# Rework of the last block's tail: join order, sums, roots, residuals and statistics shared over the engines, and the final stores

A Trainium2 kernel in raw Bass, reviewed for correctness before it was run.

## The reference

~~~python
import numpy as np
import jax
import jax.numpy as jnp
def _softmax(x, axis=-1):
    return jax.nn.softmax(x, axis=axis)
def _gelu(x):
    return jax.nn.gelu(x, approximate=True)
def _silu(x):
    return jax.nn.silu(x)
def _sigmoid(x):
    return jax.nn.sigmoid(x)
def _layernorm(x, axis=-1, eps=1e-05):
    m = jnp.mean(x, axis=axis, keepdims=True)
    v = jnp.var(x, axis=axis, keepdims=True)
    return (x - m) / jnp.sqrt(v + eps)
def _scatter_add(tgt, idx, src, axis=0):
    return tgt.at[idx].add(src)
def _segment_sum(src, seg, n):
    return jax.ops.segment_sum(src, seg, n)
kernel_name = 'mk_seq_postln_d1_jaxref_r2_eff1e5'
def setup_inputs(seed: int=0):
    np.random.seed(seed)
    _w = jnp.asarray
    def _L0_attn_setup():
        import jax, jax.numpy as jnp
        import numpy as np
        import math
        NUM_RFS = 512
        DIM = 512
        OUT_DIM = 512
        B, S = (4, 1024)
        def _rfs(xw, ab, AB, gs):
            dot_products = jnp.einsum('...d,rd->...r', xw, ab[:, None] * gs)
            correction = (0.5 * jnp.sum(xw * xw, axis=-1))[..., None] * (ab * ab)
            return 1.0 / math.sqrt(NUM_RFS) * AB * jnp.exp(dot_products - correction)
        key = jax.random.key(seed)
        k1, k2, k3, k4 = jax.random.split(key, 4)
        x = jax.random.normal(k1, (B, S, DIM), dtype=jnp.float32) * 0.03
        input_weights = jax.random.normal(k2, (OUT_DIM, DIM), dtype=jnp.float32) * 0.03
        xis = jax.random.uniform(k3, (NUM_RFS,), dtype=jnp.float32) * 0.5
        proj_matrix = jax.random.normal(k4, (NUM_RFS, DIM), dtype=jnp.float32)
        return {'x': x, 'input_weights': input_weights, 'xis': xis, 'proj_matrix': proj_matrix}
    _L0_attn_in = _L0_attn_setup()
    def _L0_ffn_setup():
        import jax, jax.numpy as jnp
        import numpy as np
        INPUT_SIZE = 512
        OUTPUT_SIZE = 512
        key = jax.random.key(seed)
        kx, kt, kp, ktn, kpn = jax.random.split(key, 5)
        x = jax.random.normal(kx, (8, 1024, INPUT_SIZE), dtype=jnp.float32)
        theta = jax.random.normal(kt, (INPUT_SIZE, OUTPUT_SIZE), dtype=jnp.float32) * 0.02
        phi = jax.random.normal(kp, (INPUT_SIZE, OUTPUT_SIZE), dtype=jnp.float32) * 0.02
        theta_noise = jax.random.normal(ktn, (INPUT_SIZE, OUTPUT_SIZE), dtype=jnp.float32) * 0.01
        phi_noise = jax.random.normal(kpn, (INPUT_SIZE, OUTPUT_SIZE), dtype=jnp.float32) * 0.01
        return {'x': x, 'theta': theta, 'phi': phi, 'theta_noise': theta_noise, 'phi_noise': phi_noise}
    _L0_ffn_in = _L0_ffn_setup()
    _d = {'L0_attn_x': _L0_attn_in['x'], 'L0_attn_input_weights': _L0_attn_in['input_weights'], 'L0_attn_xis': _L0_attn_in['xis'], 'L0_attn_proj_matrix': _L0_attn_in['proj_matrix'], 'L0_ffn_theta': _L0_ffn_in['theta'], 'L0_ffn_phi': _L0_ffn_in['phi'], 'L0_ffn_theta_noise': _L0_ffn_in['theta_noise'], 'L0_ffn_phi_noise': _L0_ffn_in['phi_noise']}
    _x0 = _d['L0_attn_x']
    _d['L0_attn_x'] = jax.random.normal(jax.random.fold_in(jax.random.key(seed), 1), (4, 2048, 512), dtype=_x0.dtype)
    del _x0
    return _d
def reference(L0_attn_x, L0_attn_input_weights, L0_attn_xis, L0_attn_proj_matrix, L0_ffn_theta, L0_ffn_phi, L0_ffn_theta_noise, L0_ffn_phi_noise):
    def _L0_attn_ref(x, input_weights, xis, proj_matrix):
        import jax, jax.numpy as jnp
        import numpy as np
        import math
        NUM_RFS = 512
        DIM = 512
        OUT_DIM = 512
        B, S = (4, 1024)
        def _rfs(xw, ab, AB, gs):
            dot_products = jnp.einsum('...d,rd->...r', xw, ab[:, None] * gs)
            correction = (0.5 * jnp.sum(xw * xw, axis=-1))[..., None] * (ab * ab)
            return 1.0 / math.sqrt(NUM_RFS) * AB * jnp.exp(dot_products - correction)
        ab = xis
        AB = jnp.exp(xis)
        weights = _rfs(input_weights, ab, AB, proj_matrix)
        feats = _rfs(x, ab, AB, proj_matrix)
        return jnp.einsum('bsr,or->bso', feats, weights)
    def _L0_ffn_ref(x, theta, phi, theta_noise, phi_noise):
        import jax, jax.numpy as jnp
        import numpy as np
        INPUT_SIZE = 512
        OUTPUT_SIZE = 512
        real = jnp.einsum('bti,io->bto', x, jnp.cos(theta + theta_noise))
        imag = jnp.einsum('bti,io->bto', x, jnp.sin(phi + phi_noise))
        return jnp.sqrt(real * real + imag * imag)
    x = L0_attn_x
    x = _layernorm(x + _L0_attn_ref(x, L0_attn_input_weights, L0_attn_xis, L0_attn_proj_matrix), axis=-1)
    x = _layernorm(x + _L0_ffn_ref(x, L0_ffn_theta, L0_ffn_phi, L0_ffn_theta_noise, L0_ffn_phi_noise), axis=-1)
    return x
_drawn_inputs = setup_inputs
def setup_inputs(seed=0):
    import zlib
    import numpy as np
    out = dict(_drawn_inputs(seed))
    spreads = {}
    factors = {'L0_ffn_theta': 8.0, 'L0_ffn_theta_noise': 8.0}
    for name, (base, spread) in spreads.items():
        noise = np.random.default_rng([zlib.crc32(name.encode()), seed]).standard_normal(out[name].shape)
        drawn = base * np.exp(spread * noise) if base else spread * noise
        out[name] = jnp.asarray(drawn.astype(out[name].dtype))
    for name, factor in factors.items():
        out[name] = (out[name] * factor).astype(out[name].dtype)
    return out
~~~

## The kernel before

This version passed the check below.

Parts that the change does not touch are left out, as marked.

~~~python
from contextlib import ExitStack
import numpy as np
import concourse.bass as bass
from concourse import mybir
P = 128
ALU = mybir.AluOpType
ACT = mybir.ActivationFunctionType
F32 = mybir.dt.float32
F32R = mybir.dt.float32r
EPS = 1e-5
TWO_PI_A = 6.28125
TWO_PI_B = float(np.float32(2 * np.pi - TWO_PI_A))
ROUNDER = 1.5 * 2.0**23
PI_INSIDE = float(np.nextafter(np.float32(np.pi), np.float32(0)))
HALF_PI = float(np.float32(np.pi / 2))
def build(nc, xT, x, wT, xis, gsT, theta, phi, theta_noise, phi_noise, out):
    T, D = x.shape
    R = gsT.shape[1]
    O = wT.shape[1]
    B = 512
    NB = T // B
    C = D // P
    H = C // 2
    Q = H * P
# ... lines 25 to 29 left out
    turned_dram = [nc.dram_tensor(f"turned_pair_{p}", (2 * D, P), F32, kind="Internal").ap() for p in range(2)]
    norms_dram = [nc.dram_tensor(f"token_norms_{k}", (B,), F32, kind="Internal").ap() for k in range(2)]
    with ExitStack() as ctx:
        sb = lambda name, shape, dt=F32: ctx.enter_context(nc.sbuf_tensor(name, shape, dt))
        def sb_two_views(name, shape):
            with nc.sbuf_tensor(f"plain_{name}", shape, F32) as plain:
                pass
            return sb(name, shape, F32R), plain
        bank = lambda name: ctx.enter_context(nc.psum_tensor(name, [P, 512], F32))
        sem = lambda name: ctx.enter_context(nc.semaphore(name))
# ... lines 40 to 82 left out
        AB = sb("AB", [P, C])
# ... lines 84 to 98 left out
        eps = sb("eps", [P, C])
        ident = sb("ident", [P, P])
        ones = sb("ones", [P, P])
        project_ps = [bank(f"project_ps{k}") for k in range(2)]
        turn_ps = [bank(f"turn_ps{k}") for k in range(2)]
        token_ps = [bank(f"token_ps{k}") for k in range(4)]
        xis_loaded = sem("xis_loaded")
        gs_loaded = [sem(f"gs_loaded_{c}") for c in range(C)]
        wT_loaded = [sem(f"wT_loaded_{c}") for c in range(C)]
        theta_loaded = [sem(f"theta_loaded_{c}") for c in range(C)]
        noise_added = [sem(f"noise_added_{k}") for k in range(2 * C)]
        phi_loaded = [sem(f"phi_loaded_{c}") for c in range(C)]
        xT_loaded = sem("xT_loaded")
        x_loaded = [sem("x_loaded_even"), sem("x_loaded_odd")]
        norms_stored, norms_loaded = sem("norms_stored"), sem("norms_loaded")
        out_stored = [sem("out_stored_0"), sem("out_stored_1")]
        ones_made, squares_made = sem("ones_made"), sem("squares_made")
        squares_summed, block_squares_summed = sem("squares_summed"), sem("block_squares_summed")
        norm_done, norm_copied = sem("norm_done"), sem("norm_copied")
        ident_made, exponent_set, half_ab_made = sem("ident_made"), sem("exponent_set"), sem("half_ab_made")
        gs_hi_made, gs_lo_made = sem("gs_hi_made"), sem("gs_lo_made")
        wT_hi_made, wT_lo_made = sem("wT_hi_made"), sem("wT_lo_made")
        AB_made, W_scale_made = sem("AB_made"), sem("W_scale_made")
        W_hi_made, W_made = sem("W_hi_made"), sem("W_made")
        trig_step, turns_made = sem("trig_step"), sem("turns_made")
        angle_step, angle_made = sem("angle_step"), sem("angle_made")
        sine_made = sem("sine_made")
        cos_made, sin_made = sem("cos_made"), sem("sin_made")
        sums_made, sums_hi_made, T_made = sem("sums_made"), sem("sums_hi_made"), sem("T_made")
        halves_hi_made, halves_lo_made = sem("halves_hi_made"), sem("halves_lo_made")
        half_sums_made, half_sums_hi_made = sem("half_sums_made"), sem("half_sums_hi_made")
# ... lines 130 to 132 left out
        halves_landed = [sem(f"halves_landed_{p}") for p in range(2)]
        quarter_done, first_copied, joined = sem("quarter_done"), sem("first_copied"), sem("joined")
        neg_mean2_made, shift2_made, damp_made = sem("neg_mean2_made"), sem("shift2_made"), sem("damp_made")
        chunk_sums_made, mean_done, mean_copied = sem("chunk_sums_made"), sem("mean_done"), sem("mean_copied")
        centred, centred_hi_made, centred_lo_made = sem("centred"), sem("centred_hi_made"), sem("centred_lo_made")
        sumsq_done = sem("sumsq_done")
        columns_cleared, norms_turned = sem("columns_cleared"), sem("norms_turned")
        xT_hi_made, xT_lo_made = sem("xT_hi_made"), sem("xT_lo_made")
        project_done, expo_made, exp_done, F_made = sem("project_done"), sem("expo_made"), sem("exp_done"), sem("F_made")
        mix_done, y_made, stats_made, mv_made = sem("mix_done"), sem("y_made"), sem("stats_made"), sem("mv_made")
        var_made, rstd_made, z_made = sem("var_made"), sem("rstd_made"), sem("z_made")
        turn_done, zT_hi_made, zT_made = sem("turn_done"), sem("zT_hi_made"), sem("zT_made")
        phase_done, square_done, sum_made, mag_made = sem("phase_done"), sem("square_done"), sem("sum_made"), sem("mag_made")
        y2_made, stats2_made, mv2_made = sem("y2_made"), sem("stats2_made"), sem("mv2_made")
        var2_made, rstd2_made, out_made = sem("var2_made"), sem("rstd2_made"), sem("out_made")
        last_residual_made, last_out_made = sem("last_residual_made"), sem("last_out_made")
        WARM_UP = 8
        TURN_CREDIT = 2
        SQUARE_CREDIT = 2 * C
        STORE_CREDIT = 16
        PHASE_ORDER = [(j, part) for j in range(C) for part in range(2)]
        PHASE_ORDER_FIRST = [(j, part) for part in range(2) for j in range(C)]
        PLAIN = 2
        QUARTER_ORDER = ["M1", "M6", "M7", "M5", "M2", "M4", "M3"]
        QUARTER_ORDER_LAST = ["M1", "M4", "M2", "M6", "M7", "M5", "M3"]
        QUARTERS = len(QUARTER_ORDER)
        JOIN_ORDER = ["U", "V", "C22", "W", "C11", "C21", "C12"]
        JOIN_ORDER_LAST = ["U", "C11", "V", "C22", "C21", "W", "C12"]
        JOINS = len(JOIN_ORDER)
        JOIN_CREDIT = 3
        MOVED = NB - 1 - PLAIN
        HALF_SUMS = ["S1", "S2", "S3", "S4"]
        QUARTER_SUMS = ["T1", "T4", "T3", "T2"]
        SUMS_ORDER = ["T1", "T3", "T2", "T4"]
        def joins_done(b, p, order, *names):
            return 2 * JOINS * (b - PLAIN) + JOINS * p + JOIN_CREDIT + max(order.index(name) for name in names) + 1
        NORMS_ON_PE = 2
        norm_ps = [turn_ps[1], token_ps[0]]
        FIRST_EXPONENTS = [(0, 0), (0, 1), (0, 2), (1, 0), (0, 3), (1, 1), (1, 2), (1, 3)]
        first_phase_ps = [token_ps, turn_ps + project_ps]
        wide_project_ps = project_ps + turn_ps
        QUARTER_PS = [
            {"M1": m1, "M6": token_ps[1], "M7": token_ps[2], "M5": token_ps[3], "M2": project_ps[0], "M4": project_ps[1], "M3": turn_ps[0]}
            for m1 in (token_ps[0], turn_ps[1])
        ]
        QUARTER_PS_LAST = {"M1": token_ps[0], "M6": token_ps[1], "M7": token_ps[2], "M5": token_ps[3],
# ... lines 179 to 181 left out
        def _(sp):
# ... lines 183 to 193 left out
            def load_phi(c):
                sp.dma_start(phi_angle[:, c, :], by_chunk(phi)[:, c, :]).then_inc(phi_loaded[c], 16)
            def store_out(b, j):
                sp.wait_ge(out_made, C * b + j + 1)
                sp.dma_start(out_tiles[b][j], o_tile[:, j % 2, :]).then_inc(out_stored[j % 2], 16)
            def store_squares(b, p):
                sp.wait_ge(squares_turned, 2 * (b - PLAIN) + p + 1)
                rows = turned_dram[p].rearrange("(k r) (a t) -> a r k t", r=32, t=32)
                for a in range(P // 32):
                    src = turned_squares[p][32 * a:32 * a + 32].rearrange("r i (k t) -> r (i k) t", t=32)
                    sp.dma_start(rows[a], src).then_inc(squares_stored[p], 16)
            def fetch_halves(b, p):
                sp.wait_ge(squares_stored[p], 64 * (b - PLAIN + 1))
                first, second = turned_dram[p].rearrange("(i c q) n -> i q c n", i=2, q=P)
                place = lambda lo, hi: zT_raw[:, p, lo * Q:hi * Q].rearrange("q (c n) -> q c n", n=P)
# ... lines 209 to 249 left out
                    fetch_norms(b + 3, 1 - slot)
            step(0, 0, True, first=True)
            sp.wait_ge(y_made, C * 2)
            sp.dma_start(x_tok[:, 1], x_blocks[3]).then_inc(x_loaded[1], 16)
            sp.wait_ge(project_done, C * 4)
            sp.dma_start(xT_raw[:, :, :], xT_blocks[3]).then_inc(xT_loaded, 16)
            for j in range(C):
                store_out(0, j)
            store_norms(4, 0)
            fetch_norms(4, 0)
            with sp.Fori(1, NB // 2 - 1) as pair:
                for slot in range(2):
                    step(pair * 2 + slot, slot, True, moved=True)
            for slot in range(2):
                step(NB - 2 + slot, slot, False, moved=(slot == 0))
            store_out(NB - 1, 0)
            store_out(NB - 1, 1)
            for i in range(2):
                sp.wait_ge(last_out_made, i + 1)
                sp.dma_start(out_tiles[NB - 1][2 + i], z[:, i, :]).then_inc(out_stored[i], 16)
            for k in range(2):
                sp.wait_ge(out_stored[k], STORE_CREDIT + 16 * NB * C // 2)
        @block.gpsimd
        def _(pool):
            pool.memset(norm_col[:, :, :], 0.0).then_inc(columns_cleared, 1)
            pool.memset(neg_half[:, :], -0.5).then_inc(exponent_set, 1)
            pool.memset(eps[:, :], EPS).then_inc(exponent_set, 1)
            pool.memset(minus_one[:, :], -1.0).then_inc(exponent_set, 1)
            pool.memset(ones[:, :], 1.0).then_inc(ones_made, 1)
            pool.memset(ident[:, :], 0.0).then_inc(ident_made, 1)
            pool.wait_ge(ident_made, 1)
            pool.affine_select(out=ident[:, :], in_=ident[:, :], compare_op=ALU.not_equal, fill=1.0,
                               base=0, pattern=[[-1, P]], channel_multiplier=1).then_inc(ident_made, 1)
            for c in range(C):
                pool.wait_ge(wT_hi_made, c + 1)
                pool.tensor_tensor(turned(zT_lo, c), z[:, c, :], turned(zT_hi, c).bitcast(F32), ALU.subtract).then_inc(wT_lo_made, 1)
            def add_noise(buf, c, noise, loaded, n):
# ... lines 287 to 308 left out
            for c in range(C):
                add_noise(phi_angle, c, phi_noise, phi_loaded, C)
            def inverse_root(b, j, mv_ready, moments, shift, shifted, shifted_made, root, root_made):
                n = C * b + j + 1
                pool.wait_ge(mv_ready, n)
                pool.tensor_tensor(shifted[:, j:j + 1], moments[:, j, 1:2], shift, ALU.add).then_inc(shifted_made, 1)
                pool.wait_ge(shifted_made, n)
                pool.tensor_tensor(root[:, j:j + 1], shifted[:, j:j + 1], neg_half[:, 0:1], ALU.pow).then_inc(root_made, 1)
            def root1(b, j):
                inverse_root(b, j, mv_made, mv, eps[:, 0:1], var_eps, var_made, rstd, rstd_made)
            def root2(b, j, shift):
                inverse_root(b, j, mv2_made, mv2, shift, var_eps2, var2_made, rstd2, rstd2_made)
            def make_damp(b):
                pool.wait_ge(mv_made, C * (b + 1))
                pool.tensor_tensor(damp[:, :], mv[:, :, 1], eps[:, :], ALU.add).then_inc(damp_made, 1)
# ... lines 324 to 331 left out
            def centre(k, raw, parts_made):
                pool.wait_ge(parts_made, C)
                pool.wait_ge(mean_copied, k + 1)
                for c in range(C):
                    pool.tensor_tensor(raw[:, c, :], raw[:, c, :], column_means[k], ALU.subtract).then_inc(centred, 1)
            def pair_sum(b, p):
                pool.wait_ge(square_done, 2 * C * b + C * p + C + SQUARE_CREDIT)
                pool.tensor_tensor(parts[:, p, :, 0, :], parts[:, p, :, 0, :], parts[:, p, :, 1, :], ALU.add).then_inc(sum_made, 2)
            def pair_residual2(b, p):
                pool.wait_ge(mag_made, C * b + 2 * p + 2)
                pool.tensor_tensor(parts[:, p, :, 0, :], z[:, 2 * p:2 * p + 2, :], parts[:, p, :, 0, :], ALU.add).then_inc(y2_made, 2)
            def pair_scale2(b, p):
                n = C * b + 2 * p + 2
                both = slice(2 * p, 2 * p + 2)
                pool.wait_ge(mv2_made, n)
                pool.wait_ge(damp_made, 2 * b)
                pool.tensor_tensor(var_eps2[:, both], mv2[:, both, 1], damp[:, both], ALU.add).then_inc(var2_made, 2)
                pool.tensor_tensor(neg_mean2[:, both], mv2[:, both, 0], minus_one[:, :], ALU.mult).then_inc(neg_mean2_made, 2)
                pool.wait_ge(var2_made, n)
                pool.tensor_tensor(rstd2[:, both], var_eps2[:, both], neg_half[:, :], ALU.pow).then_inc(rstd2_made, 2)
                pool.wait_ge(rstd2_made, n)
                pool.wait_ge(neg_mean2_made, n - C)
                pool.tensor_tensor(shift2[:, both], neg_mean2[:, both], rstd2[:, both], ALU.mult).then_inc(shift2_made, 2)
            pool.wait_ge(exponent_set, 3)
            root1(0, 0)
# ... lines 357 to 363 left out
            sum_chunks(1, phi_turns)
            centre(0, theta_turns, cos_made)
            centre(1, phi_turns, sin_made)
            for j in range(C):
                root2(0, j, eps[:, 0:1])
            make_damp(1)
            pair_sum(1, 0)
            pair_residual2(1, 0)
            def step(b):
                pair_sum(b - 1, 1)
                pair_scale2(b - 1, 0)
                pair_scale2(b - 1, 1)
                make_damp(b)
                pair_sum(b, 0)
                pair_residual2(b, 0)
            with pool.Fori(PLAIN, NB) as b:
                step(b)
            pool.wait_ge(square_done, 2 * C * NB + SQUARE_CREDIT - 1)
            pool.tensor_tensor(parts[:, 1, 1, 0, :], parts[:, 1, 1, 0, :], parts[:, 1, 1, 1, :], ALU.add).then_inc(sum_made, 1)
            pool.wait_ge(mag_made, C * NB - 1)
            pool.tensor_tensor(parts[:, 1, 1, 0, :], z[:, 3, :], parts[:, 1, 1, 0, :], ALU.add).then_inc(last_residual_made, 1)
            pair_scale2(NB - 1, 0)
            root2(NB - 1, 2, damp[:, 2:3])
            root2(NB - 1, 3, damp[:, 3:4])
        @block.scalar
        def _(act):
            act.sem_inc(square_done, SQUARE_CREDIT)
            def sum_square(q, j, slot, k):
                n = C * (q - NORMS_ON_PE) + j
                if not (isinstance(q, int) and n == 0):
                    act.wait_ge(sumsq_done, n)
                nc.scalar.activation(unused[:, :], x_tok[:, slot, j, :], ACT.Square,
                                     accum_out=norm_col[:, k, j:j + 1]).then_inc(sumsq_done, 1)
            def square_columns(q, c, src):
                nc.scalar.activation(squares[q][c], src[:, c, :], ACT.Square).then_inc(squares_made, 1)
            def copy_norms(q):
                act.wait_ge(norm_done, q + 1)
# ... lines 401 to 451 left out
            def first_step():
# ... lines 453 to 455 left out
                def square(j, part):
                    act.wait_ge(phase_done, PHASE_ORDER_FIRST.index((j, part)) + 1)
                    nc.scalar.activation((re2_first, im2_first)[part][:, j, :], first_phase_ps[part][j][:, :],
                                         ACT.Square).then_inc(square_done, 1)
                def magnitude(j):
                    act.wait_ge(sum_made, j + 1)
                    nc.scalar.activation(mag_first[:, j, :], re2_first[:, j, :], ACT.Sqrt).then_inc(mag_made, 1)
                round_turned(0)
                cosine(0)
# ... lines 465 to 496 left out
                magnitude(3)
            def pair_roots(b, p):
                act.wait_ge(sum_made, C * b + 2 * p + 2)
                nc.scalar.activation(parts[:, p, :, 0, :], parts[:, p, :, 0, :], ACT.Sqrt).then_inc(mag_made, 2)
            def norm2(b, j):
                p, i = j // 2, j % 2
                act.wait_ge(shift2_made, C * (b - 1) + j + 1)
                act.wait_ge(out_stored[i], 32 * b + 16 * p + STORE_CREDIT)
                nc.scalar.activation(o_tile[:, i, :], parts[:, p, i, 0, :], ACT.Identity, scale=rstd2[:, j:j + 1],
                                     bias=shift2[:, j:j + 1]).then_inc(out_made, 1)
            def second_step():
                b = 1
# ... lines 509 to 530 left out
                def square(j, part):
                    use = 2 * j + part
                    if j >= 2:
                        act.wait_ge(out_made, 2 * part + (j - 2) + 1)
                    act.wait_ge(phase_done, 2 * C * b + use + 1)
                    nc.scalar.activation(parts[:, j // 2, j % 2, part, :], token_ps[use % 4][:, :],
                                         ACT.Square).then_inc(square_done, 1)
                def round_sums(name):
                    k = QUARTER_SUMS.index(name)
# ... lines 540 to 563 left out
            def step(b, pair, slot, more, ahead):
# ... lines 565 to 570 left out
                def round_first(p):
                    act.wait_ge(turn_done, C * PLAIN + 2 * p + 1)
                    nc.scalar.activation(zT_hi[:, p, 0:2 * Q], turn_ps[0][:, :], ACT.Copy).then_inc(halves_hi_made, 1)
                def round_second(p):
                    act.wait_ge(turn_done, C * PLAIN + 2 * p + 2)
                    nc.scalar.activation(zT_raw[:, p, 6 * Q:7 * Q], turn_ps[1][:, 0:Q], ACT.Copy).then_inc(halves_hi_made, 1)
                    nc.scalar.activation(zT_hi[:, p, 2 * Q:3 * Q], turn_ps[1][:, Q:2 * Q], ACT.Copy).then_inc(halves_hi_made, 1)
# ... lines 578 to 581 left out
                def copy_first(p):
                    act.wait_ge(quarter_done, 2 * QUARTERS * s + QUARTERS * p + order.index("M1") + 1)
                    from_bank = (QUARTER_PS[p] if more else QUARTER_PS_LAST)["M1"]
                    nc.scalar.activation(parts[:, p, 0, 0, :], from_bank[:, :], ACT.Copy).then_inc(first_copied, 1)
                def square_tile(p, i):
                    act.wait_ge(joined, joins_done(b, p, join_order, *(("C11", "C12"), ("C21", "C22"))[i]))
                    nc.scalar.activation(parts[:, p, i, :, :], parts[:, p, i, :, :], ACT.Square).then_inc(square_done, 2)
                def load_table(function):
                    nc.scalar.activation(table_sink[:, :], ab[:, 0:1], function)
# ... lines 591 to 606 left out
                    load_table(ACT.Sqrt)
                    if ahead:
                        act.wait_ge(x_loaded[slot], 16 * (pair + 2))
                        for j in range(C):
                            sum_square(b + 3, j, slot, 1 - slot)
                        act.wait_ge(xT_loaded, 16 * (b + 3))
                        round_columns(0)
                        round_columns(1)
                    copy_first(1)
                    square_tile(0, 1)
                    square_tile(0, 0)
                    pair_roots(b, 0)
                    square_tile(1, 1)
                    square_tile(1, 0)
                    return
                round_first(0)
                round_second(0)
                copy_first(0)
                round_half_sums(0)
                norm2(b - 1, 2)
                norm2(b - 1, 3)
                round_first(1)
                round_second(1)
                round_half_sums(1)
                square_tile(0, 1)
                copy_first(1)
                square_tile(0, 0)
                pair_roots(b, 0)
                def square_part(name, i, part):
                    act.wait_ge(joined, joins_done(b, 1, join_order, name))
                    nc.scalar.activation(parts[:, 1, i, part, :], parts[:, 1, i, part, :], ACT.Square).then_inc(square_done, 1)
                square_part("C11", 0, 0)
                square_part("C22", 1, 1)
                square_part("C21", 1, 0)
                square_part("C12", 0, 1)
            first_step()
            second_step()
            with act.Fori(1, NB // 2 - 1) as pair:
                for slot in range(2):
                    step(pair * 2 + slot, pair, slot, True, True)
            step(NB - 2, NB // 2 - 1, 0, True, False)
            step(NB - 1, NB // 2 - 1, 1, False, False)
            for n, i in enumerate((1, 0)):
                act.wait_ge(sum_made, C * NB - 1 + n)
                nc.scalar.activation(parts[:, 1, i, 0, :], parts[:, 1, i, 0, :], ACT.Sqrt).then_inc(mag_made, 1)
            norm2(NB - 1, 0)
            norm2(NB - 1, 1)
        @block.tensor
        def _(pe):
            pe.sem_inc(joined, JOIN_CREDIT)
            def project_part(o, c, j, rhs_hi, rhs_lo):
                cols = slice(j * P, (j + 1) * P)
                nc.tensor.matmul(o, gs_hi[:, c, cols], rhs_hi[:, c, :], start=(c == 0), stop=False)
                nc.tensor.matmul(o, gs_hi[:, c, cols], rhs_lo[:, c, :], start=False, stop=False)
                return nc.tensor.matmul(o, gs_lo[:, c, cols], rhs_hi[:, c, :], start=False, stop=(c == C - 1))
            def project(j, bank):
                for c in range(C):
                    last = project_part(bank[:, :], c, j, xT_hi, xT_lo)
                last.then_inc(project_done, 1)
            pe.wait_ge(ident_made, 2)
            for _ in range(WARM_UP):
                nc.tensor.matmul(turn_ps[0][:, :P], ident[:, :], ident[:, :], start=True, stop=True)
# ... lines 669 to 683 left out
            def sum_norms(q):
                nc.tensor.matmul(norm_ps[q][:, :], ones[:, :], squares[q][0], start=True, stop=True).then_inc(norm_done, 1)
            pe.wait_ge(ones_made, 1)
            pe.wait_ge(squares_summed, 3)
# ... lines 688 to 720 left out
            def turn(b, j):
                pe.wait_ge(y_made, C * b + j + 1)
                if j >= 2:
                    pe.wait_ge(half_sums_made, 8 * (b - PLAIN) + 4)
                transposes(j)
            def phase_part(o, j, part, c):
# ... lines 727 to 731 left out
            def first_step():
# ... lines 733 to 741 left out
                for j in range(C):
                    pe.wait_ge(square_done, SQUARE_CREDIT - C + j + 1)
                    mix_part(j, C - 1).then_inc(mix_done, 1)
                pe.wait_ge(xT_lo_made, 2 * C)
# ... lines 746 to 750 left out
                for part, js in ((0, range(C)), (1, range(2)), (1, (2,)), (1, (3,))):
                    made = (cos_made, sin_made)[part]
                    for c in range(C):
                        pe.wait_ge(made, c + 1)
                        for j in js:
                            if part == 0 and c == 0:
# ... lines 757 to 762 left out
            def second_step():
                b = 1
                pe.wait_ge(F_made, C * (b + 1))
                for j in range(C):
                    pe.wait_ge(square_done, 2 * C * b + SQUARE_CREDIT - C + j + 1)
                    mix(b, j)
                    if j < 2:
# ... lines 770 to 779 left out
                for j, part in PHASE_ORDER:
# ... lines 781 to 785 left out
                    else:
                        pe.wait_ge(square_done, 2 * C * b + SQUARE_CREDIT + use - 3)
                    for c in range(C):
                        last = phase_part(token_ps[use % 4][:, :], j, part, c)
# ... lines 790 to 898 left out
            BEFORE_MIX = [("U",), ("U",), ("V",), ("W", "C22")]
            BEFORE_PROJECT = [("C11",), ("C21",), ("C12",), ("C12",)]
# ... lines 901 to 935 left out
        def _(dve):
# ... lines 937 to 1066 left out
            def first_step():
# ... lines 1068 to 1119 left out
                def add_squares(j):
                    dve.wait_ge(square_done, C + j + 1 + SQUARE_CREDIT)
                    tt(re2_first[:, j, :], re2_first[:, j, :], im2_first[:, j, :], ALU.add).then_inc(sum_made, 1)
                add_squares(0)
                add_squares(1)
# ... lines 1125 to 1128 left out
            def second_step():
                b, slot = 1, 1
                dve.wait_ge(x_loaded[slot], 16)
                dve.wait_ge(y2_made, 1)
                residual1(b, slot, 0)
                stats1(b, 0)
                stats1_made(b, 0)
                moments1(0)
                split_columns(2, 0)
                dve.wait_ge(y2_made, 2)
                residual1(b, slot, 1)
                first_residual2(2)
                split_columns(2, 1)
                dve.wait_ge(y2_made, 3)
                residual1(b, slot, 2)
                stats1(b, 1)
                stats1_made(b, 1)
                moments1(1)
                first_residual2(3)
                dve.wait_ge(y2_made, 4)
                residual1(b, slot, 3)
                stats1(b, 2)
# ... lines 1151 to 1180 left out
                T1, T4, T3, T2 = upper_cos, lower_cos, upper_sin, lower_sin
                tt(T1, upper_sin, upper_cos, ALU.subtract).then_inc(sums_made, 1)
                dve.wait_ge(sums_made, 1)
                tt(T3, lower_sin, upper_sin, ALU.subtract).then_inc(sums_made, 1)
                first_norm2(0)
                first_norm2(1)
                dve.wait_ge(sums_made, 2)
                tt(T2, lower_sin, T1, ALU.subtract).then_inc(sums_made, 1)
                dve.wait_ge(sums_made, 3)
                tt(T4, lower_cos, T2, ALU.subtract).then_inc(sums_made, 1)
                first_stats2(2)
                first_stats2(3)
# ... lines 1193 to 1209 left out
            def pair_residual2(b, p):
                dve.wait_ge(mag_made, C * b + 2 * p + 2)
                tt(parts[:, p, :, 0, :], z[:, 2 * p:2 * p + 2, :], parts[:, p, :, 0, :], ALU.add).then_inc(y2_made, 2)
            def step(b, pair, slot, more, ahead):
                s = b - PLAIN
                order = QUARTER_ORDER if more else QUARTER_ORDER_LAST
                join_order = JOIN_ORDER if more else JOIN_ORDER_LAST
                def turn_squares(p):
                    both = slice(2 * p, 2 * p + 2)
                    dve.wait_ge(y_made, C * b + 2 * p + 2)
                    nc.vector.transpose(turned_squares[p], z[:, both, :]).then_inc(squares_turned, 1)
                def sum_halves(p, A11, A12, A21, A22):
                    n = 8 * s + 4 * p
                    S1, S2, S3, S4 = [zT_raw[:, p, (3 + k) * Q:(4 + k) * Q] for k in range(4)]
                    tt(S1, A22, A21, ALU.add).then_inc(half_sums_made, 1)
                    tt(S3, A11, A21, ALU.subtract).then_inc(half_sums_made, 1)
                    dve.wait_ge(half_sums_made, n + 1)
                    tt(S2, S1, A11, ALU.subtract).then_inc(half_sums_made, 1)
                    dve.wait_ge(half_sums_made, n + 3)
                    tt(S4, A12, S2, ALU.subtract).then_inc(half_sums_made, 1)
                def landed_half_sums(p):
                    dve.wait_ge(halves_landed[p], 48 * (s + 1))
# ... lines 1232 to 1247 left out
                def after(p, name):
                    dve.wait_ge(quarter_done, 2 * QUARTERS * s + QUARTERS * p + order.index(name) + 1)
                def joins(p, name):
                    dve.wait_ge(joined, joins_done(b, p, join_order, name))
                def product(p, name):
                    return (QUARTER_PS[p] if more else QUARTER_PS_LAST)[name][:, :]
                def join_u(p):
                    dve.wait_ge(first_copied, 2 * s + p + 1)
                    after(p, "M6")
                    tt(parts[:, p, 0, 1, :], product(p, "M6"), parts[:, p, 0, 0, :], ALU.add).then_inc(joined, 1)
                def join_v(p):
                    dve.wait_ge(out_made, C * (b - 1) + 2 * p + 2)
                    after(p, "M7")
                    joins(p, "U")
                    tt(parts[:, p, 1, 0, :], product(p, "M7"), parts[:, p, 0, 1, :], ALU.add).then_inc(joined, 1)
                def join_w(p):
                    after(p, "M5")
                    tt(parts[:, p, 0, 1, :], product(p, "M5"), parts[:, p, 0, 1, :], ALU.add).then_inc(joined, 1)
                def join_c11(p):
                    after(p, "M2")
                    tt(parts[:, p, 0, 0, :], product(p, "M2"), parts[:, p, 0, 0, :], ALU.add).then_inc(joined, 1)
                def join_c12(p):
                    after(p, "M3")
                    joins(p, "W")
                    tt(parts[:, p, 0, 1, :], product(p, "M3"), parts[:, p, 0, 1, :], ALU.add).then_inc(joined, 1)
                def join_c21(p):
                    after(p, "M4")
                    tt(parts[:, p, 1, 0, :], product(p, "M4"), parts[:, p, 1, 0, :], ALU.add).then_inc(joined, 1)
                def join_c22(p):
                    after(p, "M5")
                    joins(p, "V")
                    tt(parts[:, p, 1, 1, :], product(p, "M5"), parts[:, p, 1, 0, :], ALU.add).then_inc(joined, 1)
                dve.wait_ge(x_loaded[slot], 16 * (pair + 1))
                pair_stats2(b - 1, 0, 1)
                pair_stats2_made(b - 1, 0)
                residual1(b, slot, 0)
                pair_moments2(0)
                stats1(b, 0)
                stats1_made(b, 0)
                residual1(b, slot, 1)
                moments1(0)
                if more:
                    turn_squares(0)
                    pair_residual2(b - 1, 1)
                    pair_stats2(b - 1, 1, 0)
                    residual1(b, slot, 2)
                    pair_stats2(b - 1, 1, 1)
# ... lines 1295 to 1351 left out
                split_first(0)
                moments1(2)
                residual1(b, slot, 3)
                split_second(0)
                stats1(b, 3)
                stats1_made(b, 3)
                moments1(3)
                half_sums(0)
                split_half_sums(0)
                split_first(1)
                split_second(1)
                join_u(0)
                join_c11(0)
                half_sums(1)
                join_v(0)
                join_c22(0)
                join_c21(0)
                join_w(0)
                join_c12(0)
                split_half_sums(1)
                join_u(1)
                join_c11(1)
                join_v(1)
                join_c22(1)
                join_c21(1)
                join_w(1)
                join_c12(1)
            first_step()
            second_step()
            with dve.Fori(1, NB // 2 - 1) as pair:
                for slot in range(2):
                    step(pair * 2 + slot, pair, slot, True, True)
            step(NB - 2, NB // 2 - 1, 0, True, False)
            step(NB - 1, NB // 2 - 1, 1, False, False)
            b, n = NB - 1, C * NB - 2
            pair_stats2(b, 0, 0)
            dve.wait_ge(sum_made, C * NB - 1)
            dve.wait_ge(square_done, 2 * C * NB + SQUARE_CREDIT)
            tt(parts[:, 1, 0, 0, :], parts[:, 1, 0, 0, :], parts[:, 1, 0, 1, :], ALU.add).then_inc(sum_made, 1)
            pair_stats2(b, 0, 1)
            pair_stats2_made(b, 0)
            pair_moments2(0)
            dve.wait_ge(mag_made, C * NB)
            tt(parts[:, 1, 0, 0, :], z[:, 2, :], parts[:, 1, 0, 0, :], ALU.add).then_inc(y2_made, 1)
            for i in range(2):
                dve.wait_ge(*((y2_made, n + 1), (last_residual_made, 1))[i])
                nc.vector.bn_stats(stats2[:, 2 + i, :], parts[:, 1, i, 0, :]).then_inc(stats2_made, 1)
                dve.wait_ge(stats2_made, n + i + 1)
                moments(2 + i, stats2, mv2, mv2_made)
            for i in range(2):
                normalise(n + i + 1, 2 + i, z[:, i, :], parts[:, 1, i, 0, :], rstd2_made, mv2, rstd2, last_out_made)
def kernel(**inputs):
    import concourse.bacc as _bacc
    from concourse.bass_utils import run_bass_kernel_spmd as _run
    x = np.asarray(inputs["L0_attn_x"])
    tokens = x.reshape(-1, x.shape[-1])
    w = np.asarray(inputs["L0_attn_input_weights"])
    gs = np.asarray(inputs["L0_attn_proj_matrix"])
    laid = {
        "xT": tokens.T, "x": tokens, "wT": w.T, "xis": inputs["L0_attn_xis"], "gsT": gs.T,
        "theta": inputs["L0_ffn_theta"], "phi": inputs["L0_ffn_phi"],
        "theta_noise": inputs["L0_ffn_theta_noise"], "phi_noise": inputs["L0_ffn_phi_noise"],
    }
    nc = _bacc.Bacc("TRN2", target_bir_lowering=False, num_devices=1)
    arrays, args = {}, []
    for name, a in laid.items():
        a = np.ascontiguousarray(a)
        arrays[f"in_{name}"] = a
        args.append(nc.dram_tensor(f"in_{name}", a.shape, mybir.dt.from_np(a.dtype), kind="ExternalInput").ap())
    args.append(nc.dram_tensor("out_tokens", tokens.shape, F32, kind="ExternalOutput").ap())
# ... lines 1422 to 1425 left out
~~~

## The change

The change shortens the serial tail after the last 512-token block by starting its second layer norm tile by tile. GpSimd's loop stops one block earlier, and the last block's sums and residuals are split between GpSimd and VectorE, with each root queued on ScalarE as its tile becomes ready. The last join order forms C21 before C22, so C21 goes into the free half of the tile and C22 overwrites V. ScalarE issues the stores of the last block's first two tiles itself, and the other two stores get their own semaphore.

~~~diff
--- before.py
+++ after.py
@@ -110,9 +110,9 @@
         phi_loaded = [sem(f"phi_loaded_{c}") for c in range(C)]
         xT_loaded = sem("xT_loaded")
         x_loaded = [sem("x_loaded_even"), sem("x_loaded_odd")]
         norms_stored, norms_loaded = sem("norms_stored"), sem("norms_loaded")
-        out_stored = [sem("out_stored_0"), sem("out_stored_1")]
+        out_stored, last_stored = [sem("out_stored_0"), sem("out_stored_1")], sem("last_stored")
         ones_made, squares_made = sem("ones_made"), sem("squares_made")
         squares_summed, block_squares_summed = sem("squares_summed"), sem("block_squares_summed")
         norm_done, norm_copied = sem("norm_done"), sem("norm_copied")
         ident_made, exponent_set, half_ab_made = sem("ident_made"), sem("exponent_set"), sem("half_ab_made")
@@ -144,9 +144,9 @@
         turn_done, zT_hi_made, zT_made = sem("turn_done"), sem("zT_hi_made"), sem("zT_made")
         phase_done, square_done, sum_made, mag_made = sem("phase_done"), sem("square_done"), sem("sum_made"), sem("mag_made")
         y2_made, stats2_made, mv2_made = sem("y2_made"), sem("stats2_made"), sem("mv2_made")
         var2_made, rstd2_made, out_made = sem("var2_made"), sem("rstd2_made"), sem("out_made")
-        last_residual_made, last_out_made = sem("last_residual_made"), sem("last_out_made")
+        last_sum_made, last_residual_made, last_out_made = sem("last_sum_made"), sem("last_residual_made"), sem("last_out_made")
         WARM_UP = 8
         TURN_CREDIT = 2
         SQUARE_CREDIT = 2 * C
         STORE_CREDIT = 16
@@ -156,9 +156,9 @@
         QUARTER_ORDER = ["M1", "M6", "M7", "M5", "M2", "M4", "M3"]
         QUARTER_ORDER_LAST = ["M1", "M4", "M2", "M6", "M7", "M5", "M3"]
         QUARTERS = len(QUARTER_ORDER)
         JOIN_ORDER = ["U", "V", "C22", "W", "C11", "C21", "C12"]
-        JOIN_ORDER_LAST = ["U", "C11", "V", "C22", "C21", "W", "C12"]
+        JOIN_ORDER_LAST = ["U", "C11", "V", "C21", "C22", "W", "C12"]
         JOINS = len(JOIN_ORDER)
         JOIN_CREDIT = 3
         MOVED = NB - 1 - PLAIN
         HALF_SUMS = ["S1", "S2", "S3", "S4"]
@@ -261,15 +261,14 @@
                 for slot in range(2):
                     step(pair * 2 + slot, slot, True, moved=True)
             for slot in range(2):
                 step(NB - 2 + slot, slot, False, moved=(slot == 0))
-            store_out(NB - 1, 0)
-            store_out(NB - 1, 1)
             for i in range(2):
                 sp.wait_ge(last_out_made, i + 1)
-                sp.dma_start(out_tiles[NB - 1][2 + i], z[:, i, :]).then_inc(out_stored[i], 16)
+                sp.dma_start(out_tiles[NB - 1][2 + i], z[:, i, :]).then_inc(last_stored, 16)
             for k in range(2):
-                sp.wait_ge(out_stored[k], STORE_CREDIT + 16 * NB * C // 2)
+                sp.wait_ge(out_stored[k], STORE_CREDIT + 16 * (NB * C // 2 - 1))
+            sp.wait_ge(last_stored, 32)
         @block.gpsimd
         def _(pool):
             pool.memset(norm_col[:, :, :], 0.0).then_inc(columns_cleared, 1)
             pool.memset(neg_half[:, :], -0.5).then_inc(exponent_set, 1)
@@ -375,14 +374,21 @@
                 pair_scale2(b - 1, 1)
                 make_damp(b)
                 pair_sum(b, 0)
                 pair_residual2(b, 0)
-            with pool.Fori(PLAIN, NB) as b:
+            with pool.Fori(PLAIN, NB - 1) as b:
                 step(b)
-            pool.wait_ge(square_done, 2 * C * NB + SQUARE_CREDIT - 1)
-            pool.tensor_tensor(parts[:, 1, 1, 0, :], parts[:, 1, 1, 0, :], parts[:, 1, 1, 1, :], ALU.add).then_inc(sum_made, 1)
-            pool.wait_ge(mag_made, C * NB - 1)
-            pool.tensor_tensor(parts[:, 1, 1, 0, :], z[:, 3, :], parts[:, 1, 1, 0, :], ALU.add).then_inc(last_residual_made, 1)
+            def last_sum(n, squares, p, i):
+                pool.wait_ge(square_done, 2 * C * (NB - 1) + SQUARE_CREDIT + squares)
+                pool.tensor_tensor(parts[:, p, i, 0, :], parts[:, p, i, 0, :], parts[:, p, i, 1, :], ALU.add).then_inc(last_sum_made, 1)
+            pair_sum(NB - 2, 1)
+            pair_scale2(NB - 2, 0)
+            pair_scale2(NB - 2, 1)
+            make_damp(NB - 1)
+            last_sum(1, 2, 0, 1)
+            pool.wait_ge(mag_made, C * (NB - 1) + 2)
+            pool.tensor_tensor(parts[:, 0, 0, 0, :], z[:, 0, :], parts[:, 0, 0, 0, :], ALU.add).then_inc(last_residual_made, 1)
+            last_sum(2, 7, 1, 1)
             pair_scale2(NB - 1, 0)
             root2(NB - 1, 2, damp[:, 2:3])
             root2(NB - 1, 3, damp[:, 3:4])
         @block.scalar
@@ -618,8 +624,11 @@
                     pair_roots(b, 0)
                     square_tile(1, 1)
                     square_tile(1, 0)
                     return
+                def root_tile(p, i, made, n):
+                    act.wait_ge(made, n)
+                    nc.scalar.activation(parts[:, p, i, 0, :], parts[:, p, i, 0, :], ACT.Sqrt).then_inc(mag_made, 1)
                 round_first(0)
                 round_second(0)
                 copy_first(0)
                 round_half_sums(0)
@@ -630,28 +639,30 @@
                 round_half_sums(1)
                 square_tile(0, 1)
                 copy_first(1)
                 square_tile(0, 0)
-                pair_roots(b, 0)
+                root_tile(0, 1, last_sum_made, 1)
+                root_tile(0, 0, sum_made, C * b + 1)
                 def square_part(name, i, part):
                     act.wait_ge(joined, joins_done(b, 1, join_order, name))
                     nc.scalar.activation(parts[:, 1, i, part, :], parts[:, 1, i, part, :], ACT.Square).then_inc(square_done, 1)
                 square_part("C11", 0, 0)
-                square_part("C22", 1, 1)
-                square_part("C21", 1, 0)
+                square_part("C21", 1, 1)
+                square_part("C22", 1, 0)
                 square_part("C12", 0, 1)
+                root_tile(1, 1, last_sum_made, 2)
+                root_tile(1, 0, sum_made, C * b + 2)
             first_step()
             second_step()
             with act.Fori(1, NB // 2 - 1) as pair:
                 for slot in range(2):
                     step(pair * 2 + slot, pair, slot, True, True)
             step(NB - 2, NB // 2 - 1, 0, True, False)
             step(NB - 1, NB // 2 - 1, 1, False, False)
-            for n, i in enumerate((1, 0)):
-                act.wait_ge(sum_made, C * NB - 1 + n)
-                nc.scalar.activation(parts[:, 1, i, 0, :], parts[:, 1, i, 0, :], ACT.Sqrt).then_inc(mag_made, 1)
-            norm2(NB - 1, 0)
-            norm2(NB - 1, 1)
+            for j in range(2):
+                norm2(NB - 1, j)
+                act.wait_ge(out_made, C * (NB - 1) + j + 1)
+                act.dma_start(out_tiles[NB - 1][j], o_tile[:, j, :]).then_inc(out_stored[j], 16)
         @block.tensor
         def _(pe):
             pe.sem_inc(joined, JOIN_CREDIT)
             def project_part(o, c, j, rhs_hi, rhs_lo):
@@ -1271,13 +1282,23 @@
                     joins(p, "W")
                     tt(parts[:, p, 0, 1, :], product(p, "M3"), parts[:, p, 0, 1, :], ALU.add).then_inc(joined, 1)
                 def join_c21(p):
                     after(p, "M4")
-                    tt(parts[:, p, 1, 0, :], product(p, "M4"), parts[:, p, 1, 0, :], ALU.add).then_inc(joined, 1)
+                    joins(p, "V")
+                    tt(parts[:, p, 1, 0 if more else 1, :], product(p, "M4"), parts[:, p, 1, 0, :], ALU.add).then_inc(joined, 1)
                 def join_c22(p):
                     after(p, "M5")
-                    joins(p, "V")
-                    tt(parts[:, p, 1, 1, :], product(p, "M5"), parts[:, p, 1, 0, :], ALU.add).then_inc(joined, 1)
+                    joins(p, "V" if more else "C21")
+                    tt(parts[:, p, 1, 1 if more else 0, :], product(p, "M5"), parts[:, p, 1, 0, :], ALU.add).then_inc(joined, 1)
+                def sum_tile(p, squares):
+                    dve.wait_ge(square_done, 2 * C * b + SQUARE_CREDIT + squares)
+                    tt(parts[:, p, 0, 0, :], parts[:, p, 0, 0, :], parts[:, p, 0, 1, :], ALU.add).then_inc(sum_made, 1)
+                def residual_tile(p, i, n):
+                    dve.wait_ge(mag_made, n)
+                    tt(parts[:, p, i, 0, :], z[:, 2 * p + i, :], parts[:, p, i, 0, :], ALU.add).then_inc(y2_made, 1)
+                def stats_tile(j, made, n):
+                    dve.wait_ge(made, n)
+                    nc.vector.bn_stats(stats2[:, j, :], parts[:, j // 2, j % 2, 0, :]).then_inc(stats2_made, 1)
                 dve.wait_ge(x_loaded[slot], 16 * (pair + 1))
                 pair_stats2(b - 1, 0, 1)
                 pair_stats2_made(b - 1, 0)
                 residual1(b, slot, 0)
@@ -1363,44 +1384,43 @@
                 join_u(0)
                 join_c11(0)
                 half_sums(1)
                 join_v(0)
+                join_c21(0)
                 join_c22(0)
-                join_c21(0)
                 join_w(0)
                 join_c12(0)
                 split_half_sums(1)
+                sum_tile(0, 4)
+                residual_tile(0, 1, C * b + 1)
+                stats_tile(1, y2_made, C * b + 1)
                 join_u(1)
                 join_c11(1)
                 join_v(1)
+                join_c21(1)
                 join_c22(1)
-                join_c21(1)
                 join_w(1)
                 join_c12(1)
+                stats_tile(0, last_residual_made, 1)
+                sum_tile(1, 8)
+                dve.wait_ge(stats2_made, C * b + 2)
+                moments(0, stats2, mv2, mv2_made)
+                moments(1, stats2, mv2, mv2_made)
+                residual_tile(1, 1, C * b + 3)
+                residual_tile(1, 0, C * b + 4)
+                for i in range(2):
+                    stats_tile(2 + i, y2_made, C * b + 3)
+                    dve.wait_ge(stats2_made, C * b + 3 + i)
+                    moments(2 + i, stats2, mv2, mv2_made)
+                for i in range(2):
+                    normalise(C * b + 3 + i, 2 + i, z[:, i, :], parts[:, 1, i, 0, :], rstd2_made, mv2, rstd2, last_out_made)
             first_step()
             second_step()
             with dve.Fori(1, NB // 2 - 1) as pair:
                 for slot in range(2):
                     step(pair * 2 + slot, pair, slot, True, True)
             step(NB - 2, NB // 2 - 1, 0, True, False)
             step(NB - 1, NB // 2 - 1, 1, False, False)
-            b, n = NB - 1, C * NB - 2
-            pair_stats2(b, 0, 0)
-            dve.wait_ge(sum_made, C * NB - 1)
-            dve.wait_ge(square_done, 2 * C * NB + SQUARE_CREDIT)
-            tt(parts[:, 1, 0, 0, :], parts[:, 1, 0, 0, :], parts[:, 1, 0, 1, :], ALU.add).then_inc(sum_made, 1)
-            pair_stats2(b, 0, 1)
-            pair_stats2_made(b, 0)
-            pair_moments2(0)
-            dve.wait_ge(mag_made, C * NB)
-            tt(parts[:, 1, 0, 0, :], z[:, 2, :], parts[:, 1, 0, 0, :], ALU.add).then_inc(y2_made, 1)
-            for i in range(2):
-                dve.wait_ge(*((y2_made, n + 1), (last_residual_made, 1))[i])
-                nc.vector.bn_stats(stats2[:, 2 + i, :], parts[:, 1, i, 0, :]).then_inc(stats2_made, 1)
-                dve.wait_ge(stats2_made, n + i + 1)
-                moments(2 + i, stats2, mv2, mv2_made)
-            for i in range(2):
-                normalise(n + i + 1, 2 + i, z[:, i, :], parts[:, 1, i, 0, :], rstd2_made, mv2, rstd2, last_out_made)
 def kernel(**inputs):
     import concourse.bacc as _bacc
     from concourse.bass_utils import run_bass_kernel_spmd as _run
     x = np.asarray(inputs["L0_attn_x"])
~~~

## The check

The check is the build for the chip, then a run in the instruction-level simulator with its race detector on. The run must end, and the outputs must be finite and agree with the reference within bounds. The ways it can end:

A. it passes
B. a data race: two accesses to the same memory (SBUF, PSUM or DRAM) that nothing orders, a PSUM bank conflict among them
C. a semaphore race: a wait that different increments can meet, or an increment or clear that is not ordered with a wait and can change what the wait sees
D. deadlock or hang: instructions wait on each other for ever, whether the build finds the cycle, the simulator stops, or the run times out
E. NaN or inf turns up in an output or on the way
F. wrong values: finite, but they differ from the reference by more than the check allows
G. a read of memory that was never written or still holds another tile's data, or an access out of bounds
H. the build refuses the kernel: no space, an operand or instruction that the hardware rules do not allow, or a check of the builder such as low-precision accumulation
I. the chip stops the program with an error

## The review, before the run

Sizes: T = 8192, so NB = 16 and C = 4. The last step has b = 15, with SQUARE_CREDIT = 8 and STORE_CREDIT = 16.

**Join order and placement.** V sits in `parts[p,1,0]`. C21 now writes `parts[p,1,1]` from V after `joins(p, "V")`. C22 then overwrites V after `joins(p, "V" if more else "C21")`, so V is read before it is replaced. DVE issues U, C11, V, C21, C22, W, C12 for both pairs, which equals `JOIN_ORDER_LAST`. `square_part("C21", 1, 1)` and `square_part("C22", 1, 0)` follow the new places. The sum of squares is symmetric, so values hold. In the loop, `join_c21` only gains a wait that is already met. Block 14's readers of `parts[p,1,1]` are ordered by `join_v`'s `out_made` wait.

**square_done.** It stands at 128 when the last block's squares begin, and only ScalarE raises it from there. Tile (0,1) gives 130, (0,0) gives 132, C11 133, C21 134, C22 135, C12 136.
- `last_sum(1, 2, 0, 1)` waits 130.
- `sum_tile(0, 4)` waits 132.
- `last_sum(2, 7, 1, 1)` waits 135, when both halves of tile (1,1) are squared.
- `sum_tile(1, 8)` waits 136.

**sum_made.** GpSimd's `pair_sum(NB - 2, 1)` ends at 60. DVE adds 61 and 62, which the two `root_tile` calls await. DVE's first increment needs ScalarE squares that come after block 14's `norm2`, hence after GpSimd's last increment. Two engines raise this semaphore, but in a fixed order.

**mag_made, y2_made, statistics.**
- Roots give 61 to 64 in the order (0,1), (0,0), (1,1), (1,0). The waits are 61, 62 (GpSimd), 63 and 64.
- `y2_made` goes 61, 62, 63. The waits are 61 and 63; tile 0 uses `last_residual_made`.
- `stats2_made` and `mv2_made` run from 60 to 64. `pair_scale2(NB - 1, 0)` waits 62, and `root2` waits 63 and 64.
- `make_damp(NB - 1)` is kept, so the `damp_made` wait of 30 is fed as before.

**Reuse.** DVE's new `mv2` values follow the `last_residual_made` wait, which comes after GpSimd's block 14 reads of `mv2`, themselves waited on inside `pair_scale2`. `rstd2` and `shift2` are rewritten after GpSimd's wait for `mag_made` 62, which is behind block 14's `norm2` in ScalarE order. `normalise` overwrites `z[:, 0]` after GpSimd has read it, again through `last_residual_made`.

**Deadlock.** The new edge is DVE stopping at `sum_tile(0, 4)` before pair 1's joins. It needs ScalarE's `square_tile(0, 0)`, which sits behind `copy_first(1)` and so behind pair 1's M1 on TensorE. M1's inputs come from splits and rounds issued earlier, and its bank needs only pair 0's copy and joins, also earlier. ScalarE's `root_tile(0, 1)` needs GpSimd, whose last earlier block 15 wait on another engine is `mv_made` 64, met before the joins. The later chain (GpSimd `last_sum(2)`, ScalarE root, DVE residual) closes no cycle.

**Stores.** `norm2(15, j)` waits `out_stored[j]` at 496, so all earlier SP stores have landed. The ScalarE store waits for its own `out_made` and brings it to 512 = 16 + 16·31, SP's final wait. `last_stored` receives 32 and SP waits for 32. No DMA is left unwaited, and SP and ScalarE never raise `out_stored` at the same time.

**PSUM.** Pair 1's products reuse pair 0's banks behind TensorE waits in left-out lines. `joins_done` looks positions up by name, so waits built on it follow the new order. C21 moving earlier is harmless, and M5's bank still needs W, which stays later than C22.

**Build.** Two more semaphores keep the count below the 256 on the core, of which some are reserved. No tile, dtype or shape is new. `out_tiles` must be visible outside the SP function; it appears to belong with the block views at the top of `build`.

Least trust: the left-out TensorE bank waits for pair 1, together with DVE's new stop before pair 1's joins. Neither shows a fault in the visible code.

A 87%, B 4%, C 2%, D 3%, E 0.5%, F 1.5%, G 0.5%, H 1.2%, I 0.3%

Forecast: A.

## The result

The version passed the check. It also gave the right result on a Trainium2 chip.

## An earlier try

An earlier version of this change failed with a semaphore race:

~~~text
SemaphoreRace: SP (I-343) increments semaphore 130:out_stored_0 from 512 to 528 and is not ordered after Activation (I-1224)'s wait for it >= 496, which can be met by SP (I-339) (incremented it to 496) and also by this update: on hardware the wait may pass after either.
~~~

From that version to this one:

~~~diff
--- before.py
+++ after.py
@@ -105,19 +105,19 @@
         xis_loaded = sem("xis_loaded")
         gs_loaded = [sem(f"gs_loaded_{c}") for c in range(C)]
         wT_loaded = [sem(f"wT_loaded_{c}") for c in range(C)]
         theta_loaded = [sem(f"theta_loaded_{c}") for c in range(C)]
         noise_added = [sem(f"noise_added_{k}") for k in range(2 * C)]
         phi_loaded = [sem(f"phi_loaded_{c}") for c in range(C)]
         xT_loaded = sem("xT_loaded")
         x_loaded = [sem("x_loaded_even"), sem("x_loaded_odd")]
         norms_stored, norms_loaded = sem("norms_stored"), sem("norms_loaded")
-        out_stored = [sem("out_stored_0"), sem("out_stored_1")]
+        out_stored, last_stored = [sem("out_stored_0"), sem("out_stored_1")], sem("last_stored")
         ones_made, squares_made = sem("ones_made"), sem("squares_made")
         squares_summed, block_squares_summed = sem("squares_summed"), sem("block_squares_summed")
         norm_done, norm_copied = sem("norm_done"), sem("norm_copied")
         ident_made, exponent_set, half_ab_made = sem("ident_made"), sem("exponent_set"), sem("half_ab_made")
         gs_hi_made, gs_lo_made = sem("gs_hi_made"), sem("gs_lo_made")
         wT_hi_made, wT_lo_made = sem("wT_hi_made"), sem("wT_lo_made")
         AB_made, W_scale_made = sem("AB_made"), sem("W_scale_made")
         W_hi_made, W_made = sem("W_hi_made"), sem("W_made")
         trig_step, turns_made = sem("trig_step"), sem("turns_made")
@@ -258,21 +258,22 @@
             store_norms(4, 0)
             fetch_norms(4, 0)
             with sp.Fori(1, NB // 2 - 1) as pair:
                 for slot in range(2):
                     step(pair * 2 + slot, slot, True, moved=True)
             for slot in range(2):
                 step(NB - 2 + slot, slot, False, moved=(slot == 0))
             for i in range(2):
                 sp.wait_ge(last_out_made, i + 1)
-                sp.dma_start(out_tiles[NB - 1][2 + i], z[:, i, :]).then_inc(out_stored[i], 16)
+                sp.dma_start(out_tiles[NB - 1][2 + i], z[:, i, :]).then_inc(last_stored, 16)
             for k in range(2):
-                sp.wait_ge(out_stored[k], STORE_CREDIT + 16 * NB * C // 2)
+                sp.wait_ge(out_stored[k], STORE_CREDIT + 16 * (NB * C // 2 - 1))
+            sp.wait_ge(last_stored, 32)
         @block.gpsimd
         def _(pool):
             pool.memset(norm_col[:, :, :], 0.0).then_inc(columns_cleared, 1)
             pool.memset(neg_half[:, :], -0.5).then_inc(exponent_set, 1)
             pool.memset(eps[:, :], EPS).then_inc(exponent_set, 1)
             pool.memset(minus_one[:, :], -1.0).then_inc(exponent_set, 1)
             pool.memset(ones[:, :], 1.0).then_inc(ones_made, 1)
             pool.memset(ident[:, :], 0.0).then_inc(ident_made, 1)
             pool.wait_ge(ident_made, 1)
~~~

## Why

**The stores are the place a run decides.** The token count is 4 × 2048 = 8192, so NB = 16 and C = 4. The `norm2` for the last block's tile 0 runs `act.wait_ge(out_stored[i], 32 * b + 16 * p + STORE_CREDIT)`, which is 480 + 0 + 16 = 496. Blocks 0 to 14 store two tiles each into `o_tile[:, 0, :]`, so 16 + 30 × 16 = 496 means that every one has landed.

The earlier try had SP's last two stores raise `out_stored[i]` as well. The detector reported that SP's increment "is not ordered after Activation (I-1224)'s wait for it >= 496".

SP issues those stores behind `last_out_made`. That comes from `normalise` on DVE, which waits for `rstd2_made` from GpSimd. The chain reaches ScalarE only through work, such as the squares and the roots, that stands before `norm2(NB - 1, j)` in ScalarE's code. Nothing in it says that `norm2` has passed its wait.

With one older store still outstanding and the count at 480, SP's new 16 could have made 496. ScalarE could then overwrite `o_tile` under a store still reading it. That overwrite was not seen; the tool reported the unordered increment.

The version before the change raised the same semaphore from SP safely. `store_out(NB - 1, 0)` and `store_out(NB - 1, 1)` stood ahead of SP's last two stores, and each waits for `out_made`, which follows `norm2`. Moving these stores to ScalarE removed that order.

Here the last SP stores raise `last_stored`. Before the wait for 496, apart from the starting credit of 16, only SP's older stores raise `out_stored`. ScalarE's own store comes after that wait and after `act.wait_ge(out_made, C * (NB - 1) + j + 1)`, and brings the count to 512. SP's final wait is 16 + 16 × 31 = 512, plus 32 on `last_stored`. Leaving the old total of 528 would have hung SP (not run).

**`sum_made` changes hands as well, but in order.** GpSimd's `pair_sum(NB - 2, 1)` ends at 60, and DVE's `sum_tile` adds 61 and 62. ScalarE's root for block 14 waits for 60. DVE raises 61 only after `square_done` reaches 132, which ScalarE does after that root. So no new increment can meet the old wait.

**Square counts.** `square_done` stands at 128 before the last block. Pair 0's tiles give 130 for tile 1 and 132 for tile 0. C11, C21, C22 and C12 give 133 to 136. `last_sum(2, 7, 1, 1)` waits for 135, when both halves of tile (1,1) are squared. A 6 there would have let the sum read C22 unsquared (not run).

**Joins.** V lies in `parts[:, p, 1, 0, :]`. C21 now writes the other half, and C22 overwrites V after `joins(p, "V" if more else "C21")`. Swapping the order without the destinations would have let C21 replace V before C22 read it, so C22 would not have been built on V (not run). The squares of the two are added, so exchanging their halves leaves the magnitude alone.

**Statistics.** `y2_made` goes from 60 to 63, since tile 0's residual counts on `last_residual_made`. Both late `stats_tile` calls wait for 63. GpSimd's shorter loop drops block 15's step, and the code after it restores `pair_sum`, both `pair_scale2` calls and `make_damp(NB - 1)`, which `pair_scale2(NB - 1, 0)` needs.

**What is not settled.** TensorE's bank waits for pair 1 are left out, so their order rests on the pass. Only the store semaphore was tried the other way, and no timing is given.

## On a chip

The result states that this version was also right on a Trainium2 chip, so little is left open; nothing shown says how many runs were made. The Trainium skill's page "DMA: Bandwidth & Descriptors" says that completions are not in order per issuing engine, so for the earlier try a single correct chip run would not have cleared the race.

## The review in hindsight

The forecast of A was right. The deciding step was the store count: "`norm2(15, j)` waits `out_stored[j]` at 496, so all earlier SP stores have landed", with 512 as SP's final value.

There is one real gap. That sentence holds only because SP's last two stores no longer raise `out_stored`. The review records that "`last_stored` receives 32 and SP waits for 32" but never asks what the separate semaphore is for. Following `last_out_made` back through `normalise`, `rstd2_made` and GpSimd shows that it does not pass through `norm2(NB - 1, j)`. This is the spot where the earlier try failed, yet least trust went to TensorE's bank waits and DVE's new stop.

For `sum_made` the review did ask the needed question: two engines raise it, so it checked that DVE's first increment follows GpSimd's last.

## What to carry to other kernels

When an instruction moves from one engine to another, look for the order its wait gave to later increments on the old engine. For each semaphore that several engines or several DMAs raise, take every `wait_ge` below the final count and show that each later increment comes after that wait has passed or after every increment that the wait counts; a right total is not enough. Where that cannot be shown, give the late increments their own semaphore and recount the final waits.
